# Node MLP and gated FFN: reordering the output projection against the slice mix, with per-chunk waits in the down projections

A Trainium2 kernel in raw Bass, reviewed for correctness before it was run.

## The reference

~~~python
import numpy as np
import jax
import jax.numpy as jnp
def _softmax(x, axis=-1):
    return jax.nn.softmax(x, axis=axis)
def _gelu(x):
    return jax.nn.gelu(x, approximate=True)
def _silu(x):
    return jax.nn.silu(x)
def _sigmoid(x):
    return jax.nn.sigmoid(x)
def _layernorm(x, axis=-1, eps=1e-05):
    m = jnp.mean(x, axis=axis, keepdims=True)
    v = jnp.var(x, axis=axis, keepdims=True)
    return (x - m) / jnp.sqrt(v + eps)
def _scatter_add(tgt, idx, src, axis=0):
    return tgt.at[idx].add(src)
def _segment_sum(src, seg, n):
    return jax.ops.segment_sum(src, seg, n)
kernel_name = 'mk_gps_d1_gnn_r8_7c1fde'
def setup_inputs(seed: int=0):
    np.random.seed(seed)
    _w = jnp.asarray
    def _rec_inputs():
        import jax
        import jax.numpy as jnp
        _gk = jax.random.key(seed)
        x = -6.415e-05 + 1 * jax.random.normal(jax.random.fold_in(_gk, 1), (2500, 512), jnp.float32)
        src = jax.random.randint(jax.random.fold_in(_gk, 2), (40000,), 0, 2500, jnp.int32)
        dst = jnp.minimum((2500 * jax.random.uniform(jax.random.fold_in(_gk, 3), (40000,)) ** 2.0).astype(jnp.int32), 19999)
        _o = jnp.argsort(dst, stable=True)
        src = src[_o]
        dst = dst[_o]
        edge_type_10 = jax.random.randint(jax.random.fold_in(_gk, 12), (40000,), 0, 10, jnp.int32)
        edge_weight = 0.000747931 + 0.998196 * jax.random.normal(jax.random.fold_in(_gk, 13), (40000,), jnp.float32)
        return (x, src, dst, edge_type_10, edge_weight)
    x, src, dst, edge_type_10, edge_weight = _rec_inputs()
    def _L0_gnn_setup():
        import jax, jax.numpy as jnp
        import numpy as np
        N, E, H, D, C, L = (2500, 40000, 8, 64, 512, 2)
        def layer_norm(x, g, b, eps=1e-05):
            mu = x.mean(-1, keepdims=True)
            var = ((x - mu) ** 2).mean(-1, keepdims=True)
            return (x - mu) / jnp.sqrt(var + eps) * g + b
        key = jax.random.key(seed)
        ks = jax.random.split(key, 14)
        s = 0.02
        x = jax.random.normal(ks[0], (N, C), jnp.float32)
        edge_index = jax.random.randint(ks[1], (2, E), 0, N, jnp.int32)
        edge_type = jax.random.randint(ks[2], (E,), 0, 10, jnp.int32)
        edge_repre = jax.random.normal(ks[3], (E,), jnp.float32)
        Wq = jax.random.normal(ks[4], (L, C, C), jnp.float32) * s
        Wk = jax.random.normal(ks[5], (L, C, C), jnp.float32) * s
        Wv = jax.random.normal(ks[6], (L, C, C), jnp.float32) * s
        Ws = jax.random.normal(ks[7], (L, C, C), jnp.float32) * s
        bq = jnp.zeros((L, C), jnp.float32)
        bk = jnp.zeros((L, C), jnp.float32)
        bv = jnp.zeros((L, C), jnp.float32)
        bs = jnp.zeros((L, C), jnp.float32)
        W1 = jax.random.normal(ks[8], (C, 2 * C), jnp.float32) * s
        b1 = jnp.zeros((2 * C,), jnp.float32)
        W2 = jax.random.normal(ks[9], (2 * C, C), jnp.float32) * s
        b2 = jnp.zeros((C,), jnp.float32)
        ln_g = jnp.ones((C,), jnp.float32)
        ln_b = jnp.zeros((C,), jnp.float32)
        return {'x': x, 'edge_index': edge_index, 'edge_type': edge_type, 'edge_repre': edge_repre, 'Wq': Wq, 'bq': bq, 'Wk': Wk, 'bk': bk, 'Wv': Wv, 'bv': bv, 'Ws': Ws, 'bs': bs, 'W1': W1, 'b1': b1, 'W2': W2, 'b2': b2, 'ln_g': ln_g, 'ln_b': ln_b}
    _L0_gnn_all = _L0_gnn_setup()
    _L0_gnn_in = {k: v for k, v in _L0_gnn_all.items() if k in ('Wq', 'bq', 'Wk', 'bk', 'Wv', 'bv', 'Ws', 'bs', 'W1', 'b1', 'W2', 'b2', 'ln_g', 'ln_b')}
    del _L0_gnn_all
    def _L0_mix_setup():
        import jax, jax.numpy as jnp
        import numpy as np
        DIM = 512
        HEADS = 8
        DIM_HEAD = 64
        SLICE = 32
        INNER = HEADS * DIM_HEAD
        key = jax.random.key(seed)
        ks = jax.random.split(key, 8)
        B, N = (8, 1024)
        s = 0.02
        return {'x': jax.random.normal(ks[0], (B, N, DIM), dtype=jnp.float32), 'W_in': jax.random.normal(ks[1], (DIM, INNER), dtype=jnp.float32) * s, 'b_in': jnp.zeros((INNER,), dtype=jnp.float32), 'Wq': jax.random.normal(ks[2], (DIM_HEAD, SLICE), dtype=jnp.float32) * s, 'Wk': jax.random.normal(ks[3], (DIM_HEAD, SLICE), dtype=jnp.float32) * s, 'Wv': jax.random.normal(ks[4], (DIM_HEAD, DIM_HEAD), dtype=jnp.float32) * s, 'W_out': jax.random.normal(ks[5], (INNER, DIM), dtype=jnp.float32) * s, 'b_out': jnp.zeros((DIM,), dtype=jnp.float32)}
    _L0_mix_all = _L0_mix_setup()
    _L0_mix_in = {k: v for k, v in _L0_mix_all.items() if k in ('W_in', 'b_in', 'Wq', 'Wk', 'Wv', 'W_out', 'b_out')}
    del _L0_mix_all
    def _L0_ffn_setup():
        import jax, jax.numpy as jnp
        import numpy as np
        DIM = 512
        FFN_DIM = 1408
        GROUP = 128
        EPS = 1e-05
        def _quantize_weight(w, group_size):
            o, i = w.shape
            wg = w.reshape(o, i // group_size, group_size)
            scale = jnp.mean(jnp.abs(wg), axis=-1, keepdims=True) + EPS
            wq = jnp.clip(jnp.round(wg / scale), -1.0, 1.0) * scale
            return wq.reshape(o, i)
        def _bitlinear(x, w, group_size=GROUP):
            wq = w + jax.lax.stop_gradient(_quantize_weight(w, group_size) - w)
            return jnp.einsum('bsd,fd->bsf', x, wq)
        key = jax.random.key(seed)
        k_x, k_g, k_u, k_d = jax.random.split(key, 4)
        x = jax.random.normal(k_x, (8, 512, DIM), dtype=jnp.float32)
        sd_in = 1.0 / np.sqrt(DIM)
        sd_ffn = 1.0 / np.sqrt(FFN_DIM)
        w_gate = jax.random.normal(k_g, (FFN_DIM, DIM), dtype=jnp.float32) * sd_in
        w_up = jax.random.normal(k_u, (FFN_DIM, DIM), dtype=jnp.float32) * sd_in
        w_down = jax.random.normal(k_d, (DIM, FFN_DIM), dtype=jnp.float32) * sd_ffn
        return {'x': x, 'w_gate': w_gate, 'w_up': w_up, 'w_down': w_down}
    _L0_ffn_all = _L0_ffn_setup()
    _L0_ffn_in = {k: v for k, v in _L0_ffn_all.items() if k in ('w_gate', 'w_up', 'w_down')}
    del _L0_ffn_all
    return {'x': x, 'src': src, 'dst': dst, 'edge_type_10': edge_type_10, 'edge_weight': edge_weight, 'L0_gnn_Wq': _L0_gnn_in['Wq'], 'L0_gnn_bq': _L0_gnn_in['bq'], 'L0_gnn_Wk': _L0_gnn_in['Wk'], 'L0_gnn_bk': _L0_gnn_in['bk'], 'L0_gnn_Wv': _L0_gnn_in['Wv'], 'L0_gnn_bv': _L0_gnn_in['bv'], 'L0_gnn_Ws': _L0_gnn_in['Ws'], 'L0_gnn_bs': _L0_gnn_in['bs'], 'L0_gnn_W1': _L0_gnn_in['W1'], 'L0_gnn_b1': _L0_gnn_in['b1'], 'L0_gnn_W2': _L0_gnn_in['W2'], 'L0_gnn_b2': _L0_gnn_in['b2'], 'L0_gnn_ln_g': _L0_gnn_in['ln_g'], 'L0_gnn_ln_b': _L0_gnn_in['ln_b'], 'L0_mix_W_in': _L0_mix_in['W_in'], 'L0_mix_b_in': _L0_mix_in['b_in'], 'L0_mix_Wq': _L0_mix_in['Wq'], 'L0_mix_Wk': _L0_mix_in['Wk'], 'L0_mix_Wv': _L0_mix_in['Wv'], 'L0_mix_W_out': _L0_mix_in['W_out'], 'L0_mix_b_out': _L0_mix_in['b_out'], 'L0_ffn_w_gate': _L0_ffn_in['w_gate'], 'L0_ffn_w_up': _L0_ffn_in['w_up'], 'L0_ffn_w_down': _L0_ffn_in['w_down']}
def reference(x, src, dst, edge_type_10, edge_weight, L0_gnn_Wq, L0_gnn_bq, L0_gnn_Wk, L0_gnn_bk, L0_gnn_Wv, L0_gnn_bv, L0_gnn_Ws, L0_gnn_bs, L0_gnn_W1, L0_gnn_b1, L0_gnn_W2, L0_gnn_b2, L0_gnn_ln_g, L0_gnn_ln_b, L0_mix_W_in, L0_mix_b_in, L0_mix_Wq, L0_mix_Wk, L0_mix_Wv, L0_mix_W_out, L0_mix_b_out, L0_ffn_w_gate, L0_ffn_w_up, L0_ffn_w_down):
    import jax
    import jax.numpy as jnp
    def _L0_gnn_ref(x, edge_index, edge_type, edge_repre, Wq, bq, Wk, bk, Wv, bv, Ws, bs, W1, b1, W2, b2, ln_g, ln_b):
        import jax, jax.numpy as jnp
        import numpy as np
        N, E, H, D, C, L = (2500, 40000, 8, 64, 512, 2)
        def layer_norm(x, g, b, eps=1e-05):
            mu = x.mean(-1, keepdims=True)
            var = ((x - mu) ** 2).mean(-1, keepdims=True)
            return (x - mu) / jnp.sqrt(var + eps) * g + b
        src, dst = (edge_index[0], edge_index[1])
        enc = x
        scale = 1.0 / jnp.sqrt(jnp.float32(D))
        for l in range(L):
            q = (x @ Wq[l] + bq[l]).reshape(N, H, D)
            k = (x @ Wk[l] + bk[l]).reshape(N, H, D)
            v = (x @ Wv[l] + bv[l]).reshape(N, H, D)
            a = (q[dst] * k[src]).sum(-1) * scale
            amax = jax.ops.segment_max(a, dst, num_segments=N)
            amax = jnp.where(jnp.isfinite(amax), amax, 0.0)
            e = jnp.exp(a - amax[dst])
            denom = jax.ops.segment_sum(e, dst, num_segments=N)
            alpha = e / (denom[dst] + 1e-16)
            agg = jax.ops.segment_sum(alpha[:, :, None] * v[src], dst, num_segments=N).reshape(N, C)
            x = agg + (x @ Ws[l] + bs[l]) + enc
        x = layer_norm(x, ln_g, ln_b)
        x = jax.nn.relu(x @ W1 + b1) @ W2 + b2 + x
        x = layer_norm(x, ln_g, ln_b)
        return x + enc
    def _L0_mix_ref(x, W_in, b_in, Wq, Wk, Wv, W_out, b_out):
        import jax, jax.numpy as jnp
        import numpy as np
        DIM = 512
        HEADS = 8
        DIM_HEAD = 64
        SLICE = 32
        INNER = HEADS * DIM_HEAD
        B, N, C = x.shape
        x_mid = (x @ W_in + b_in).reshape(B, N, HEADS, DIM_HEAD).transpose(0, 2, 1, 3)
        q = x_mid @ Wq
        k = x_mid @ Wk
        v = x_mid @ Wv
        q = jax.nn.softmax(q, axis=-1)
        k = jax.nn.softmax(k, axis=-2)
        kv = jnp.einsum('bhns,bhnc->bhsc', k, v)
        qkv = jnp.einsum('bhns,bhsc->bhnc', q, kv)
        qkv = qkv.transpose(0, 2, 1, 3).reshape(B, N, INNER)
        return qkv @ W_out + b_out
    def _L0_ffn_ref(x, w_gate, w_up, w_down):
        import jax, jax.numpy as jnp
        import numpy as np
        DIM = 512
        FFN_DIM = 1408
        GROUP = 128
        EPS = 1e-05
        def _quantize_weight(w, group_size):
            o, i = w.shape
            wg = w.reshape(o, i // group_size, group_size)
            scale = jnp.mean(jnp.abs(wg), axis=-1, keepdims=True) + EPS
            wq = jnp.clip(jnp.round(wg / scale), -1.0, 1.0) * scale
            return wq.reshape(o, i)
        def _bitlinear(x, w, group_size=GROUP):
            wq = w + jax.lax.stop_gradient(_quantize_weight(w, group_size) - w)
            return jnp.einsum('bsd,fd->bsf', x, wq)
        gate = _bitlinear(x, w_gate)
        up = _bitlinear(x, w_up)
        h = jax.nn.silu(gate) * up
        return _bitlinear(h, w_down)
    edge_index = jnp.stack([src, dst])
    xn = _layernorm(x, axis=-1)
    x = x + _L0_gnn_ref(xn, edge_index, edge_type_10, edge_weight, L0_gnn_Wq, L0_gnn_bq, L0_gnn_Wk, L0_gnn_bk, L0_gnn_Wv, L0_gnn_bv, L0_gnn_Ws, L0_gnn_bs, L0_gnn_W1, L0_gnn_b1, L0_gnn_W2, L0_gnn_b2, L0_gnn_ln_g, L0_gnn_ln_b) + _L0_mix_ref(xn[None], L0_mix_W_in, L0_mix_b_in, L0_mix_Wq, L0_mix_Wk, L0_mix_Wv, L0_mix_W_out, L0_mix_b_out)[0]
    x = x + _L0_ffn_ref(_layernorm(x, axis=-1)[None], L0_ffn_w_gate, L0_ffn_w_up, L0_ffn_w_down)[0]
    return x
_drawn_inputs = setup_inputs
def setup_inputs(seed=0):
    import zlib
    import numpy as np
    out = dict(_drawn_inputs(seed))
    spreads = {'L0_gnn_bq': (0.0, 2.0),
     'L0_gnn_bk': (0.0, 2.0),
     'L0_gnn_bv': (0.0, 0.658),
     'L0_gnn_bs': (0.0, 0.672),
     'L0_gnn_b1': (0.0, 1.833),
     'L0_gnn_b2': (0.0, 0.796),
     'L0_gnn_ln_g': (1.0, 0.2),
     'L0_gnn_ln_b': (0.0, 0.392),
     'L0_mix_b_in': (0.0, 0.8),
     'L0_mix_b_out': (0.0, 0.76)}
    factors = {'L0_gnn_Wq': 4.442,
     'L0_gnn_Wk': 4.323,
     'L0_mix_W_in': 8.0,
     'L0_mix_Wq': 8.0,
     'L0_mix_Wk': 8.0,
     'L0_mix_Wv': 8.0,
     'L0_mix_W_out': 8.0,
     'L0_gnn_W1': 2.992,
     'L0_ffn_w_gate': 3.365,
     'L0_ffn_w_up': 3.164,
     'L0_ffn_w_down': 3.167}
    for name, (base, spread) in spreads.items():
        noise = np.random.default_rng([zlib.crc32(name.encode()), seed]).standard_normal(out[name].shape)
        drawn = base * np.exp(spread * noise) if base else spread * noise
        out[name] = jnp.asarray(drawn.astype(out[name].dtype))
    for name, factor in factors.items():
        out[name] = (out[name] * factor).astype(out[name].dtype)
    return out
~~~

## The kernel before

This version passed the check below.

Parts that the change does not touch are left out, as marked.

~~~python
from contextlib import ExitStack
import concourse.bass as bass
from concourse import mybir
P = 128
N = 2500
C = 512
KC = C // P
H = 8
D = C // H
E = 40000
LAYERS = 2
NT = -(-N // P)
NP = NT * P
LAST = N - (NT - 1) * P
ET = -(-E // P)
EK = -(-ET // P)
CH = 16
G = -(-(ET + NT - 1) // CH)
SLOTS = CH * G
RUN = G * P
U = 16
TURNS = SLOTS // U
GN = 4
GROUPS = NT // GN
NODES = GN * P
NEG = -1e30
EPS = 1e-5
F1 = 2 * C
FFN = 1408
FK = FFN // P
SL = 32
AW = C + H
# ... lines 33 to 36 left out
ALU = mybir.AluOpType
ACT = mybir.ActivationFunctionType
AX = mybir.AxisListType
class Memory:
# ... lines 41 to 47 left out
    def sb(self, name, shape, dt=F32):
        return self.stack.enter_context(self.nc.sbuf_tensor(f"{self.prefix}_{name}", shape, dt))
    def ps(self, name, shape, dt=F32):
        return self.stack.enter_context(self.nc.psum_tensor(f"{self.prefix}_{name}", shape, dt))
    def sem(self, name):
        self.sems.append(self.nc.alloc_semaphore(f"{self.prefix}_{name}"))
# ... lines 54 to 62 left out
def one(ap):
    return ap.rearrange("p o c -> p (o c)")
def product(pe, out, left, right, start, stop):
    for n, (i, j) in enumerate(((0, 1), (1, 0), (0, 0))):
        last = pe.matmul(out, left[i], right[j], start=start and n == 0, stop=stop and n == 2)
# ... lines 68 to 79 left out
def make_constants(nc, mem, T):
# ... lines 81 to 88 left out
    with ExitStack() as stack:
# ... lines 90 to 92 left out
        with nc.Block() as block:
# ... lines 94 to 102 left out
            def _(vec):
# ... lines 104 to 110 left out
                vec.wait_ge(flipped, 1)
                vec.tensor_copy(T["of_head"][:], flip[:]).then_inc(done, 1)
            @block.tensor
            def _(pe):
                pe.wait_ge(masks, 2)
                pe.transpose(flip[:], T["head_of"][:], ident[:]).then_inc(flipped, 1)
def share_edges(nc, mem, T):
    T["full_at"] = mem.sb("full_at", [P, NT], I32)
# ... lines 119 to 126 left out
def order_edges(nc, a, T, ordered):
    with ExitStack() as stack:
        m = Memory(nc, stack, "disorder")
        R, W = 125, E // 125
# ... lines 131 to 165 left out
    with ExitStack() as stack:
        m = Memory(nc, stack, "order")
        EP = ET * P
        CHUNK = E // 10
# ... lines 170 to 179 left out
        FAR = 2 * NP
# ... lines 181 to 185 left out
        with nc.Block() as block:
# ... lines 187 to 218 left out
            def _(vec):
                with vec.If(disordered(vec)):
# ... lines 221 to 230 left out
                    def turn(t):
                        PER = 7
# ... lines 233 to 251 left out
def index_edges(nc, a, T, ordered, xn_dram):
    with ExitStack() as stack:
# ... lines 254 to 293 left out
        landed, filled, built, step_done, counted, summed, picked, placed, spread_done, turned, ends_done, ends_sum \
            = (m.sem(x) for x in ("landed", "filled", "built", "steps", "counted", "summed", "picked", "placed",
# ... lines 296 to 304 left out
        with nc.Block() as block:
# ... lines 306 to 350 left out
            def _(vec):
# ... lines 352 to 444 left out
                for n, (g, k) in enumerate(flip_groups):
                    vec.wait_ge(turned, n + 1)
                    vec.tensor_copy(seg[:, g * P:(g + k) * P], pst[n % 2][:, 0:k * P]).then_inc(copied, 1)
                vec.wait_ge(copied, len(flip_groups))
                same, first, last = T["same"], T["first"], T["last"]
                c.then(vec.memset(same[:, 0:1], NEG))
# ... lines 451 to 492 left out
def project_nodes(nc, a, T, layer, x_dram, enc_dram, k_dram, v_dram, base_dram):
    with ExitStack() as stack:
        m = Memory(nc, stack, f"proj{layer}")
        names = ("s", "k", "v", "q")
        RAW = 4
        S_, K_, V_, Q_ = range(4)
# ... lines 499 to 518 left out
        with nc.Block() as block:
            @block.sync
            def _(sp):
                for b in range(2):
                    sp.dma_start(x[:, b, :], x_dram[b * P:(b + 1) * P, :]).then_inc(x_in[b], 16)
                for j, n in enumerate(names):
                    for k in range(KC):
                        i = j * KC + k
                        if i >= RAW:
                            sp.wait_ge(w_lows, i + 1 - RAW)
                        sp.dma_start(raw[:, i % RAW, :], a[f"L0_gnn_W{n}"][layer, k * P:(k + 1) * P, :]
                                     ).then_inc(w_in[i % RAW], 16)
                    sp.dma_start(bias[:, j], a[f"L0_gnn_b{n}"][layer, :].partition_broadcast(P)).then_inc(bias_in, 16)
                def pair(t, end):
# ... lines 533 to 536 left out
                    for b in range(2):
                        if later(t):
                            sp.wait_ge(base_out[b], t * 16)
                        sp.dma_start(enc[:, b, :], enc_dram[bass.ds((t * 2 + b) * P, P), :]).then_inc(enc_in[b], 16)
                    for b in range(2):
                        sp.wait_ge(ready, t * 8 + b * 4 + S_ + 1)
                        sp.dma_start(base_dram[bass.ds((t * 2 + b) * P, P), :], enc[:, b, :]).then_inc(base_out[b], 16)
                turns_ahead(sp, T2, pair)
                for b in range(2):
                    sp.wait_ge(base_out[b], 16 * T2)
            @block.tensor
            def _(pe):
                def flip(t, b):
                    pe.wait_ge(x_in[b], t * 16 + 16)
                    for k in range(KC):
# ... lines 552 to 554 left out
                def pair(t, end):
                    for b in range(2):
# ... lines 557 to 559 left out
                        for j in range(4):
                            if later(t) or b:
                                pe.wait_ge(ready, t * 8 + b * 4 + j - 3)
                            else:
                                pe.wait_ge(w_lows, (j + 1) * KC)
                            for k in range(KC):
                                last = product(pe, psP[j][:], [xT[:, b, i, k, :] for i in range(2)],
# ... lines 567 to 591 left out
            def _(vec):
# ... lines 593 to 597 left out
                for i in range(4 * KC):
                    vec.wait_ge(w_highs, i + 1)
                    vec.tensor_tensor(w[:, 1, i, :], raw[:, i % RAW, :], w[:, 0, i, :].bitcast(F32),
                                      ALU.subtract).then_inc(w_lows, 1)
                    if i == KC - 1:
                        low(0, 0)
                vec.wait_ge(bias_in, 16 * 4)
                def pair(t, end):
                    for b in range(2):
# ... lines 607 to 609 left out
                        for j in range(4):
                            vec.wait_ge(projected, t * 8 + b * 4 + j + 1)
                            if j == S_:
                                vec.wait_ge(biased, i + 1)
                                vec.tensor_tensor(enc[:, b, :], psP[j][:], enc[:, b, :], ALU.add).then_inc(ready, 1)
                                continue
                            if later(t) and j == K_:
# ... lines 617 to 630 left out
            def _(pool):
                pool.wait_ge(bias_in, 16 * 4)
                def pair(t):
                    for b in range(2):
                        pool.wait_ge(enc_in[b], t * 16 + 16)
                        pool.tensor_tensor(enc[:, b, :], enc[:, b, :], bias[:, S_, :], ALU.add).then_inc(biased, 1)
                turns(pool, T2, pair)
def gather(pool, T, bufs, table, landed, freed, started):
# ... lines 639 to 647 left out
def score_edges(nc, a, T, layer, k_dram, scores):
    with ExitStack() as stack:
        m = Memory(nc, stack, f"score{layer}")
        h, B = U // 2, 4
        V = 2
# ... lines 653 to 666 left out
        ACT_SUMS = U // B * (B - V) * H
        def of_turn(t):
            return scores[:, bass.ds(t * U * H, U * H)].rearrange("p (j w) -> p j w", j=U // B)
        with nc.Block() as block:
# ... lines 671 to 707 left out
            def _(pe):
                def flip(batch, j):
                    pe.wait_ge(hots, batch * B + B)
                    for i in range(B):
# ... lines 712 to 764 left out
def soften(nc, T, layer, scores, weights):
    with ExitStack() as stack:
# ... lines 767 to 787 left out
        with nc.Block() as block:
# ... lines 789 to 819 left out
            def _(vec):
                c = Chain(vec, steps)
                same, first, last = T["same"], T["first"], T["last"]
                for n, (g, k) in enumerate(parts):
                    vec.wait_ge(turned, n + 1)
                    vec.tensor_copy(rows[:, g * P:(g + k) * P], pst[n % 2][:, 0:k, :].rearrange("p k e -> p (k e)")
                                    ).then_inc(in_rows, 1)
                vec.wait_ge(in_rows, len(parts))
                c.then(vec.tensor_tensor_scan(run[:], same[:, 0:RUN], rows[:], NEG, ALU.add, ALU.max))
                c.wait()
# ... lines 830 to 956 left out
def combine(nc, a, T, layer, agg, x, out_dram):
    final = layer == LAYERS - 1
    with ExitStack() as stack:
# ... lines 960 to 963 left out
        ON_POOL = 3 * GN
# ... lines 965 to 972 left out
        with nc.Block() as block:
            @block.sync
            def _(sp):
# ... lines 976 to 978 left out
                for g in range(GROUPS):
# ... lines 980 to 983 left out
                    else:
                        sp.wait_ge(done_vec, (g + 1) * GN - ON_POOL)
                    sp.dma_start(rows_of(out_dram, g), x[:, g * GN:(g + 1) * GN, :]).then_inc(stored, 16)
                sp.wait_ge(stored, 16 * GROUPS)
            @block.vector
            def _(vec):
# ... lines 990 to 1013 left out
                if final:
# ... lines 1015 to 1018 left out
                    for t in range(ON_POOL, NT):
                        vec.wait_ge(scaled_vec, t + 1 - ON_POOL)
                        vec.tensor_tensor(x[:, t, :], x[:, t, :], gb[:, 1], ALU.add).then_inc(done_vec, 1)
            @block.scalar
# ... lines 1023 to 1079 left out
def node_mlp(nc, a, T, y_dram, enc_dram, qT, folded, x3_dram, y3_dram):
    with ExitStack() as stack:
        m = Memory(nc, stack, "mlp")
        FC = F1 // P
        RAW = 4
# ... lines 1085 to 1107 left out
        (y_in, yres_in, enc_in, turned, yT_high, yT_in, hidden, h_in, hT_high, hT_in, out_done, z_in, steps, x3_done,
         y3_done) = (
            m.sem(s) for s in ("y_in", "yres_in", "enc_in", "turned", "yT_high", "yT_in", "hidden", "h_in", "hT_high",
                               "hT_in", "out_done", "z_in", "steps", "x3_done", "y3_done"))
        ln, ln3 = LayerNorm(nc, m, GN), LayerNorm(nc, m, GN, "ln3")
        halves = F1 // C
        pieces = [(a["L0_gnn_W1"][k * P:(k + 1) * P, e * C:(e + 1) * C], lambda i, k=k, e=e: w1[:, i, k, e * C:(e + 1) * C])
                  for k in range(KC) for e in range(halves)]
        W1_PIECES = len(pieces)
        pieces += [(a["L0_gnn_W2"][f * P:(f + 1) * P, :], lambda i, f=f: w2[:, i, f, :]) for f in range(FC)]
        def rows_of(dram, g):
            return dram[bass.ds(g * NODES, NODES), :].rearrange("(t p) c -> p t c", p=P)
        def over(j):
            return rowsb[:, j, :].unsqueeze(1).to_broadcast([P, GN, C])
        with nc.Block() as block:
            @block.sync
            def _(sp):
                sp.dma_start(y[:], rows_of(y_dram, 0)).then_inc(y_in, 16)
                sp.dma_start(b1[:], a["L0_gnn_b1"].rearrange("(f p) -> p f", p=P), allow_slow_non_contiguous=True
                             ).then_inc(b1_in, 16)
                for i, (rows, _part) in enumerate(pieces):
                    if i == W1_PIECES + RAW:
                        sp.wait_ge(turned, GN)
                        sp.dma_start(y[:], rows_of(y_dram, 1)).then_inc(y_in, 16)
                    if i >= RAW:
                        sp.wait_ge(w_lows, i + 1 - RAW)
                    sp.dma_start(raw[:, i % RAW, :], rows).then_inc(w_in[i % RAW], 16)
                sp.dma_start(yres[:], rows_of(y_dram, 0)).then_inc(yres_in, 16)
                sp.dma_start(enc[:], rows_of(enc_dram, 0)).then_inc(enc_in, 16)
                sp.dma_start(x[:], rows_of(a["x"], 0)).then_inc(x_in, 16)
                for j, n in enumerate(("L0_gnn_b2", "L0_gnn_ln_g", "L0_gnn_ln_b", "L0_mix_b_out")):
# ... lines 1139 to 1144 left out
                def group(g, end):
                    if later(g) and not end:
                        sp.wait_ge(turned, g * GN + GN)
                        sp.dma_start(y[:], rows_of(y_dram, g + 1)).then_inc(y_in, 16)
                    if later(g):
                        sp.wait_ge(enc_used, g)
                        sp.dma_start(enc[:], rows_of(enc_dram, g)).then_inc(enc_in, 16)
                        leave(g - 1)
                        sp.wait_ge(y3_out, g * 16)
# ... lines 1154 to 1158 left out
                        else:
                            sp.dma_start(x[:], rows_of(a["x"], g)).then_inc(x_in, 16)
                    if not end:
                        sp.wait_ge(z_in, g * GN + GN)
                        sp.dma_start(yres[:], rows_of(y_dram, g + 1)).then_inc(yres_in, 16)
                turns_ahead(sp, GROUPS, group)
                leave(GROUPS - 1)
                sp.wait_ge(x3_out, 16 * GROUPS)
                sp.wait_ge(y3_out, 16 * GROUPS)
            @block.tensor
            def _(pe):
                def flip(g, n):
                    if n == 0:
                        pe.wait_ge(y_in, g * 16 + 16)
                    if later(g) or n >= 2:
                        pe.wait_ge(yT_in, g * GN + n - 1)
                    for k in range(KC):
                        last = pe.transpose(psT[n % 2][:, k, :], y[:, n, k * P:(k + 1) * P], T["ident"][:])
                    last.then_inc(turned, 1)
                for n in range(GN):
                    flip(0, n)
                def group(g, end):
                    if not later(g):
                        pe.wait_ge(w_lows, W1_PIECES)
                    pe.wait_ge(yT_in, g * GN + GN)
                    for f in range(FC):
                        if later(g) or f >= 2:
                            pe.wait_ge(h_in, g * FC + f - 1)
                        fs = slice(f * P, (f + 1) * P)
                        for k in range(KC):
                            last = product(pe, psH[f % 2][:], [w1[:, i, k, fs] for i in range(2)],
                                           [yT[:, i, k, :] for i in range(2)], start=(k == 0), stop=(k == KC - 1))
                        last.then_inc(hidden, 1)
                    if not end:
                        flip(g + 1, 0)
                        flip(g + 1, 1)
                    pe.wait_ge(q_in, g + 1)
                    for n in range(GN):
                        if later(g) or n >= 2:
                            pe.wait_ge(enc_mixed, g * GN + n - 1)
                        for e in range(2):
                            last = pe.matmul(psX[n % 2][:], q[:, e, n * P:(n + 1) * P], folded[:, e, :],
                                             start=(e == 0), stop=(e == 1))
                        last.then_inc(mixed, 1)
                    if not later(g):
                        pe.wait_ge(w_lows, len(pieces))
                    pe.wait_ge(hT_in, g * FC + FC)
                    for n in range(GN):
                        if later(g) or n >= 2:
                            pe.wait_ge(z_in, g * GN + n - 1)
                        for f in range(FC):
                            last = product(pe, psO[n % 2][:], [hT[:, i, f, n * P:(n + 1) * P] for i in range(2)],
                                           [w2[:, i, f, :] for i in range(2)], start=(f == 0),
                                           stop=(f == FC - 1))
                        last.then_inc(out_done, 1)
                        if not end and n + 2 < GN:
                            flip(g + 1, n + 2)
                turns_ahead(pe, GROUPS, group)
            @block.scalar
            def _(act):
                def high(g, n):
                    act.wait_ge(turned, g * GN + n + 1)
                    act.copy(yT[:, 0, :, n * P:(n + 1) * P], psT[n % 2][:]).then_inc(yT_high, 1)
                def stage_q(g):
                    act.copy(q[:], qT[:, :, bass.ds(g * NODES, NODES)]).then_inc(q_in, 1)
                def part_high(i):
                    act.wait_ge(w_in[i % RAW], i // RAW * 16 + 16)
                    act.copy(pieces[i][1](0), raw[:, i % RAW, :]).then_inc(w_highs, 1)
                for i in range(W1_PIECES):
                    if i in (2, 3, 4, 5):
                        high(0, i - 2)
                    part_high(i)
                stage_q(0)
                act.wait_ge(b1_in, 16)
                act.wait_ge(ln.have_eps, 1)
                act.wait_ge(ln3.have_eps, 1)
                def group(g, end):
                    for f in range(FC):
                        act.wait_ge(hidden, g * FC + f + 1)
                        if later(g) or f >= 2:
                            act.wait_ge(hT_in, g * FC + f - 1)
                        act.activation(h[:, f % 2, :], psH[f % 2][:], ACT.Relu, bias=b1[:, f:f + 1]).then_inc(h_in, 1)
                        act.wait_ge(h_in, g * FC + f + 1)
                        act.copy(hT[:, 0, f, :], h[:, f % 2, :]).then_inc(hT_high, 1)
                        if not later(g):
                            part_high(W1_PIECES + f)
                        if later(g) and f == 2:
                            ln.root(act, g - 1)
                        if later(g) and f == 6:
                            ln3.root(act, g - 1)
                    if not end:
                        for n in range(GN):
                            high(g + 1, n)
                        act.wait_ge(mixed, g * GN + GN)
                        act.sem_inc(q_free, 1)
                        stage_q(g + 1)
# ... lines 1255 to 1258 left out
            def _(pool):
# ... lines 1260 to 1262 left out
                    pool.wait_ge(yres_in, g * 16 + 16)
                    pool.tensor_tensor(yres[:, n, :], yres[:, n, :], rowsb[:, 0, :], ALU.add).then_inc(yres_biased, 1)
                def group(g, end):
                    for f in range(FC):
                        pool.wait_ge(hT_high, g * FC + f + 1)
                        pool.tensor_tensor(hT[:, 1, f, :], h[:, f % 2, :], hT[:, 0, f, :].bitcast(F32),
                                           ALU.subtract).then_inc(hT_in, 1)
                        if later(g) and f >= FC - GN:
                            y_biased(g, f - (FC - GN))
                    if not later(g):
                        pool.wait_ge(b_in, 16 * 4)
                        for n in range(GN):
                            y_biased(0, n)
                        pool.tensor_tensor(rowsb[:, 3, :], rowsb[:, 3, :], rowsb[:, 2, :], ALU.add).then_inc(b_sum, 1)
                        pool.wait_ge(b_sum, 1)
                    pool.wait_ge(x_in, g * 16 + (32 if end else 16))
                    pool.tensor_tensor(x[:], x[:], over(3), ALU.add).then_inc(x_biased, 1)
                turns_ahead(pool, GROUPS, group)
            @block.vector
            def _(vec):
                def low(g, n):
                    vec.wait_ge(yT_high, g * GN + n + 1)
                    vec.tensor_tensor(yT[:, 1, :, n * P:(n + 1) * P], psT[n % 2][:],
                                      yT[:, 0, :, n * P:(n + 1) * P].bitcast(F32), ALU.subtract).then_inc(yT_in, 1)
                for i, (_rows, part) in enumerate(pieces):
                    if i in (2, 3, 4, 5):
                        low(0, i - 2)
                    vec.wait_ge(w_highs, i + 1)
                    vec.tensor_tensor(part(1), raw[:, i % RAW, :], part(0).bitcast(F32), ALU.subtract
                                      ).then_inc(w_lows, 1)
                vec.wait_ge(b_in, 16 * 4)
                def group(g, end):
                    c = Chain(vec, steps, g * (GN + 1))
                    if not end:
                        low(g + 1, 0)
                        low(g + 1, 1)
                    vec.wait_ge(enc_in, g * 16 + 16)
                    for n in range(GN):
                        vec.wait_ge(mixed, g * GN + n + 1)
                        vec.tensor_tensor(enc[:, n, :], psX[n % 2][:], enc[:, n, :], ALU.add).then_inc(enc_mixed, 1)
                    vec.wait_ge(yres_biased, g * GN + GN)
                    if later(g):
                        vec.wait_ge(x3_out, g * 16)
                    for n in range(GN):
                        vec.wait_ge(out_done, g * GN + n + 1)
                        vec.tensor_tensor(z[:, n, :], psO[n % 2][:], yres[:, n, :], ALU.add).then_inc(z_in, 1)
                        if not end and n + 2 < GN:
                            low(g + 1, n + 2)
                    vec.wait_ge(z_in, g * GN + GN)
                    ln.stats(vec, lambda n: z[:, n, :], g)
                    ln.scale(vec, g)
                    for n in range(GN):
                        c.then(ln.apply(vec, n, z[:, n, :], z[:, n, :]))
                    c.wait()
                    c.then(vec.tensor_tensor(z[:], z[:], over(1), ALU.mult))
                    c.wait()
                    vec.wait_ge(enc_mixed, g * GN + GN)
                    vec.tensor_tensor(z[:], z[:], enc[:], ALU.add).then_inc(enc_used, 1)
                    vec.wait_ge(enc_used, g + 1)
                    vec.wait_ge(x_biased, g + 1)
                    vec.tensor_tensor(z[:], z[:], x[:], ALU.add).then_inc(x3_done, 1)
                    vec.wait_ge(x3_done, g + 1)
                    ln3.stats(vec, lambda n: z[:, n, :], g)
                    ln3.scale(vec, g)
                    for n in range(GN):
                        ln3.apply(vec, n, x[:, n, :], z[:, n, :]).then_inc(y3_done, 1)
                turns_ahead(vec, GROUPS, group)
def project_slices(nc, a, T, xn_dram, qT, folded):
    with ExitStack() as stack:
        m = Memory(nc, stack, "slice")
        HS = H * SL
        VW = 4 * D + 1
        raw = m.sb("raw", [P, KC, C])
        w_in = m.sb("w_in", [P, 2, KC, C], F32R)
        w_out = m.sb("w_out", [P, KC, C])
        b_in = m.sb("b_in", [P, KC])
        wqkv = m.sb("wqkv", [P, 2 * (2 * SL + D)])
        x = m.sb("x", [P, GN, C])
        xT = m.sb("xT", [P, 2, KC, NODES], F32R)
        mid = m.sb("mid", [P, KC, NODES])
        q = m.sb("q", [P, GN, HS])
        qsum = m.sb("qsum", [P, GN * H])
        kall = m.sb("kall", [P, NT, HS])
        vall = m.sb("vall", [P, NT, 2, VW])
        kmax = m.sb("kmax", [P, HS])
# ... lines 1348 to 1362 left out
        with nc.Block() as block:
# ... lines 1364 to 1392 left out
            def _(pe):
                def flip(g):
                    pe.wait_ge(s["x_in"], g * 16 + 16)
                    turn_group(pe, T, x, psT, s["turned"], s["xT_in"], lambda n: g * GN + n - 1 if n >= 2 else None)
# ... lines 1397 to 1579 left out
def quantise_weights(nc, a, T, W):
    with ExitStack() as stack:
# ... lines 1582 to 1598 left out
        with nc.Block() as block:
# ... lines 1600 to 1608 left out
            def _(act):
                def sizes_and_signs(i):
                    if i >= 2:
                        act.wait_ge(ready, (i - 1) * pieces)
                    for q, at in enumerate(piece[i]):
                        act.wait_ge(landed[i][q], 16)
                        act.activation(mag[:, i % 2, at], w[:, i % 2, at], ACT.Abs).then_inc(sized, 1)
                        act.wait_ge(sized, i * pieces + q + 1)
                        act.activation(w[:, i % 2, at], w[:, i % 2, at], ACT.Sign).then_inc(signed, 1)
                def take(i):
# ... lines 1619 to 1631 left out
            def _(vec):
                c = Chain(vec, steps)
                for i in range(3):
                    for q, at in enumerate(piece[i]):
                        def over(x):
                            return x[:, i, at].unsqueeze(2).to_broadcast([P, at.stop - at.start, P])
                        vec.wait_ge(sized, i * pieces + q + 1)
                        c.then(vec.tensor_reduce(scale[:, i, at], mag[:, i % 2, at], AX.X, ALU.add))
                        c.wait()
# ... lines 1641 to 1661 left out
            def _(pool):
                for i in range(3):
                    for q, at in enumerate(piece[i]):
                        pool.wait_ge(signed, i * pieces + q + 1)
                        pool.wait_ge(chosen, i * pieces + q + 1)
                        pool.tensor_tensor(w[:, i % 2, at], w[:, i % 2, at], mag[:, i % 2, at],
                                           ALU.mult).then_inc(ready, 1)
            @block.tensor
            def _(pe):
                for i, (_s, ro, co, _t) in enumerate(sources):
                    pe.wait_ge(ready, (i + 1) * pieces)
                    wv = w[:, i % 2].rearrange("p (r c) e -> p r c e", r=ro)
                    for b in range(batches):
# ... lines 1675 to 1683 left out
def gated_ffn(nc, a, T, W, x3_dram, y3_dram, out):
    with ExitStack() as stack:
# ... lines 1686 to 1691 left out
        h = m.sb("h", [P, 2, NODES])
        hT = m.sb("hT", [P, 2, FK, NODES], F32R)
        psT = [m.ps(f"psT{i}", [P, KC, P]) for i in range(2)]
        psP = [m.ps(f"psP{i}", [P, NODES]) for i in range(KC)]
        psO = [m.ps(f"psO{i}", [P, C]) for i in range(2)]
        (y_in, res_in, turned, yT_high, yT_in, partial, scaled, added, summed, silued, multiplied, hT_high, low_vec,
         low_pool, out_done, done, stored) = (
            m.sem(s) for s in ("y_in", "res_in", "turned", "yT_high", "yT_in", "partial", "scaled", "added", "summed",
                               "silued", "multiplied", "hT_high", "low_vec", "low_pool", "out_done", "done", "stored"))
        ON_POOL = [f for f in range(FK) if f % 2 == 1]
        ON_VEC = [f for f in range(FK) if f % 2 == 0]
# ... lines 1703 to 1706 left out
        with nc.Block() as block:
# ... lines 1708 to 1718 left out
                        sp.dma_start(y[:], rows_of(y3_dram, g + 1)).then_inc(y_in, 16)
                turns_ahead(sp, GROUPS, group)
                sp.wait_ge(done, GROUPS * GN)
                r0 = (GROUPS - 1) * NODES
                sp.dma_start(out[r0:(NT - 1) * P, :].rearrange("(t p) c -> p t c", p=P), res[:, 0:GN - 1, :]
                             ).then_inc(stored, 16)
                sp.dma_start(out[(NT - 1) * P:N, :], res[0:LAST, GN - 1, :]).then_inc(stored, 16)
                sp.wait_ge(stored, 16 * (GROUPS + 1))
            @block.tensor
            def _(pe):
                def flip(g, n):
                    if n == 0:
                        pe.wait_ge(y_in, g * 16 + 16)
                    if later(g) or n >= 2:
                        pe.wait_ge(yT_in, g * GN + n - 1)
                    for k in range(KC):
                        last = pe.transpose(psT[n % 2][:, k, :], y[:, n, k * P:(k + 1) * P], T["ident"][:])
                    last.then_inc(turned, 1)
                for n in range(GN):
                    flip(0, n)
                def group(g, end):
                    pe.wait_ge(yT_in, g * GN + GN)
                    for f in range(FK):
                        for j, w in enumerate((W["gateT"], W["upT"])):
                            s = (g * FK + f) * 2 + j
                            for k in range(KC):
                                if later(g) or f or j:
                                    pe.wait_ge(scaled if k < 2 else added, 2 * s - 1 + k % 2)
                                for part in (1, 0):
                                    last = pe.matmul(psP[k][:], w[:, k, f * P:(f + 1) * P], yT[:, part, k, :],
                                                     start=(part == 1), stop=(part == 0))
                                last.then_inc(partial, 1)
                    def down(n):
                        if later(g) or n >= 2:
                            pe.wait_ge(done, g * GN + n - 1)
                        for f in range(FK):
                            last = product(pe, psO[n % 2][:], [hT[:, i, f, n * P:(n + 1) * P] for i in range(2)],
                                           [W["downT"][:, i, f, :] for i in range(2)], start=(f == 0),
                                           stop=(f == FK - 1))
                        last.then_inc(out_done, 1)
                    if not end:
                        flip(g + 1, 0)
                        flip(g + 1, 1)
                    pe.wait_ge(low_vec, (g + 1) * len(ON_VEC))
                    pe.wait_ge(low_pool, (g + 1) * len(ON_POOL))
                    for n in range(GN):
                        down(n)
                        if not end and n + 2 < GN:
                            flip(g + 1, n + 2)
                turns_ahead(pe, GROUPS, group)
            @block.scalar
            def _(act):
                def high(g, n):
                    act.wait_ge(turned, g * GN + n + 1)
                    act.copy(yT[:, 0, :, n * P:(n + 1) * P], psT[n % 2][:]).then_inc(yT_high, 1)
                for n in range(GN):
                    high(0, n)
                def scale(g, f, j):
                    if later(g) or f >= 2:
                        act.wait_ge(multiplied, before(g, f))
                    for k in range(2):
                        act.wait_ge(partial, ((g * FK + f) * 2 + j) * KC + k + 1)
                        act.activation(sums[:, f % 2, j, k, :], psP[k][:], ACT.Copy,
                                       scale=W["means"][:, j, f * KC + k:f * KC + k + 1]).then_inc(scaled, 1)
                def smooth(g, f):
                    act.wait_ge(summed, (g * FK + f) * 2 + 1)
                    act.activation(silu[:, f % 2, :], sums[:, f % 2, 0, 0, :], ACT.Silu).then_inc(silued, 1)
                def round_h(g, f):
                    act.wait_ge(multiplied, g * FK + f + 1)
                    act.copy(hT[:, 0, f, :], h[:, f % 2, :]).then_inc(hT_high, 1)
                def group(g, end):
                    for f in range(FK + 1):
                        if f < FK:
                            scale(g, f, 0)
                        if f:
                            smooth(g, f - 1)
                        if f < FK:
                            scale(g, f, 1)
                        if f:
                            round_h(g, f - 1)
                    if not end:
# ... lines 1800 to 1803 left out
            def _(pool):
# ... lines 1805 to 1808 left out
                def group(g):
                    for f in range(FK + 1):
                        for j in range(2):
                            if f < FK:
                                total(g, f, j)
                        if f - 1 in ON_POOL:
                            pool.wait_ge(hT_high, g * FK + f)
                            pool.tensor_tensor(hT[:, 1, f - 1, :], h[:, (f - 1) % 2, :], hT[:, 0, f - 1, :].bitcast(F32),
                                               ALU.subtract).then_inc(low_pool, 1)
                turns(pool, GROUPS, group)
            @block.vector
            def _(vec):
# ... lines 1821 to 1835 left out
                def multiply(g, f):
                    vec.wait_ge(silued, g * FK + f + 1)
                    vec.wait_ge(summed, (g * FK + f) * 2 + 2)
                    if later(g) or f >= 2:
                        vec.wait_ge(hT_high, before(g, f))
                        user = f - 2 if f >= 2 else FK - 1 - f
                        if user in ON_POOL:
                            vec.wait_ge(low_pool, (g if f >= 2 else g - 1) * len(ON_POOL) + ON_POOL.index(user) + 1)
                        else:
                            vec.wait_ge(low_vec, (g if f >= 2 else g - 1) * len(ON_VEC) + ON_VEC.index(user) + 1)
                    vec.tensor_tensor(h[:, f % 2, :], silu[:, f % 2, :], sums[:, f % 2, 1, 0, :],
                                      ALU.mult).then_inc(multiplied, 1)
                def group(g, end):
                    for f in range(FK + 1):
# ... lines 1850 to 1855 left out
                        if f - 1 in ON_VEC:
                            vec.wait_ge(hT_high, g * FK + f)
                            vec.tensor_tensor(hT[:, 1, f - 1, :], h[:, (f - 1) % 2, :], hT[:, 0, f - 1, :].bitcast(F32),
                                              ALU.subtract).then_inc(low_vec, 1)
                    if not end:
                        low(g + 1, 0)
                        low(g + 1, 1)
                    vec.wait_ge(res_in, g * 16 + 16)
                    for n in range(GN):
                        vec.wait_ge(out_done, g * GN + n + 1)
                        vec.tensor_tensor(res[:, n, :], psO[n % 2][:], res[:, n, :], ALU.add).then_inc(done, 1)
                        if not end and n + 2 < GN:
                            low(g + 1, n + 2)
                turns_ahead(vec, GROUPS, group)
def gps_layer(nc, a, out):
    with ExitStack() as whole:
        kept = Memory(nc, whole, "kept")
        T = {}
        xn, k, v, base, x1, y1, x3, y3 = (nc.dram_tensor(n, (NP, C), F32).ap() for n in (
            "xn_rows", "k_rows", "v_rows", "base_rows", "x1_rows", "y1_rows", "x3_rows", "y3_rows"))
        make_constants(nc, kept, T)
        with ExitStack() as edges:
            share_edges(nc, Memory(nc, edges, "edges"), T)
            ordered = [nc.dram_tensor(n, (ET * P, 1), I32).ap() for n in ("ordered_dst", "ordered_src")]
# ... lines 1880 to 1901 left out
        W = {"gateT": kept.sb("gateT", [P, KC, FFN], F32R), "upT": kept.sb("upT", [P, KC, FFN], F32R),
# ... lines 1903 to 1905 left out
def kernel(**inputs):
# ... lines 1907 to 1911 left out
    for name in inputs:
# ... lines 1913 to 1915 left out
        aps[name] = nc.dram_tensor(name, arrays[name].shape, mybir.dt.from_np(arrays[name].dtype),
                                   kind="ExternalInput").ap()
    out = nc.dram_tensor("out", (N, C), F32, kind="ExternalOutput").ap()
# ... lines 1919 to 1921 left out
~~~

## The change

The tensor engine should begin each second-layer product as soon as its first hidden chunk has been split into high and low parts, instead of waiting for all chunks. In `node_mlp` the W2 product moves ahead of the small slice-mix product, and the vector engine takes its two evacuation loops in the same new order. In `gated_ffn` the two whole-group waits before the down projection become one wait per chunk inside the first `down(0)` pass. The arithmetic is unchanged; the aim is to shorten the tensor engine's idle time between the two layers.

~~~diff
--- before.py
+++ after.py
@@ -1191,29 +1191,30 @@
                         last.then_inc(hidden, 1)
                     if not end:
                         flip(g + 1, 0)
                         flip(g + 1, 1)
+                    if not later(g):
+                        pe.wait_ge(w_lows, len(pieces))
+                    for n in range(GN):
+                        if later(g) or n >= 2:
+                            pe.wait_ge(z_in, g * GN + n - 1)
+                        for f in range(FC):
+                            if n == 0:
+                                pe.wait_ge(hT_in, g * FC + f + 1)
+                            last = product(pe, psO[n % 2][:], [hT[:, i, f, n * P:(n + 1) * P] for i in range(2)],
+                                           [w2[:, i, f, :] for i in range(2)], start=(f == 0),
+                                           stop=(f == FC - 1))
+                        last.then_inc(out_done, 1)
+                        if not end and n + 2 < GN:
+                            flip(g + 1, n + 2)
                     pe.wait_ge(q_in, g + 1)
                     for n in range(GN):
                         if later(g) or n >= 2:
                             pe.wait_ge(enc_mixed, g * GN + n - 1)
                         for e in range(2):
                             last = pe.matmul(psX[n % 2][:], q[:, e, n * P:(n + 1) * P], folded[:, e, :],
                                              start=(e == 0), stop=(e == 1))
                         last.then_inc(mixed, 1)
-                    if not later(g):
-                        pe.wait_ge(w_lows, len(pieces))
-                    pe.wait_ge(hT_in, g * FC + FC)
-                    for n in range(GN):
-                        if later(g) or n >= 2:
-                            pe.wait_ge(z_in, g * GN + n - 1)
-                        for f in range(FC):
-                            last = product(pe, psO[n % 2][:], [hT[:, i, f, n * P:(n + 1) * P] for i in range(2)],
-                                           [w2[:, i, f, :] for i in range(2)], start=(f == 0),
-                                           stop=(f == FC - 1))
-                        last.then_inc(out_done, 1)
-                        if not end and n + 2 < GN:
-                            flip(g + 1, n + 2)
                 turns_ahead(pe, GROUPS, group)
             @block.scalar
             def _(act):
                 def high(g, n):
@@ -1295,20 +1296,20 @@
                     c = Chain(vec, steps, g * (GN + 1))
                     if not end:
                         low(g + 1, 0)
                         low(g + 1, 1)
-                    vec.wait_ge(enc_in, g * 16 + 16)
-                    for n in range(GN):
-                        vec.wait_ge(mixed, g * GN + n + 1)
-                        vec.tensor_tensor(enc[:, n, :], psX[n % 2][:], enc[:, n, :], ALU.add).then_inc(enc_mixed, 1)
                     vec.wait_ge(yres_biased, g * GN + GN)
                     if later(g):
                         vec.wait_ge(x3_out, g * 16)
                     for n in range(GN):
                         vec.wait_ge(out_done, g * GN + n + 1)
                         vec.tensor_tensor(z[:, n, :], psO[n % 2][:], yres[:, n, :], ALU.add).then_inc(z_in, 1)
                         if not end and n + 2 < GN:
                             low(g + 1, n + 2)
+                    vec.wait_ge(enc_in, g * 16 + 16)
+                    for n in range(GN):
+                        vec.wait_ge(mixed, g * GN + n + 1)
+                        vec.tensor_tensor(enc[:, n, :], psX[n % 2][:], enc[:, n, :], ALU.add).then_inc(enc_mixed, 1)
                     vec.wait_ge(z_in, g * GN + GN)
                     ln.stats(vec, lambda n: z[:, n, :], g)
                     ln.scale(vec, g)
                     for n in range(GN):
@@ -1751,17 +1752,19 @@
                     def down(n):
                         if later(g) or n >= 2:
                             pe.wait_ge(done, g * GN + n - 1)
                         for f in range(FK):
+                            if n == 0 and f in ON_VEC:
+                                pe.wait_ge(low_vec, g * len(ON_VEC) + ON_VEC.index(f) + 1)
+                            if n == 0 and f in ON_POOL:
+                                pe.wait_ge(low_pool, g * len(ON_POOL) + ON_POOL.index(f) + 1)
                             last = product(pe, psO[n % 2][:], [hT[:, i, f, n * P:(n + 1) * P] for i in range(2)],
                                            [W["downT"][:, i, f, :] for i in range(2)], start=(f == 0),
                                            stop=(f == FK - 1))
                         last.then_inc(out_done, 1)
                     if not end:
                         flip(g + 1, 0)
                         flip(g + 1, 1)
-                    pe.wait_ge(low_vec, (g + 1) * len(ON_VEC))
-                    pe.wait_ge(low_pool, (g + 1) * len(ON_POOL))
                     for n in range(GN):
                         down(n)
                         if not end and n + 2 < GN:
                             flip(g + 1, n + 2)
~~~

## The check

The check is the build for the chip, then a run in the instruction-level simulator with its race detector on. The run must end, and the outputs must be finite and agree with the reference within bounds. The ways it can end:

A. it passes
B. a data race: two accesses to the same memory (SBUF, PSUM or DRAM) that nothing orders, a PSUM bank conflict among them
C. a semaphore race: a wait that different increments can meet, or an increment or clear that is not ordered with a wait and can change what the wait sees
D. deadlock or hang: instructions wait on each other for ever, whether the build finds the cycle, the simulator stops, or the run times out
E. NaN or inf turns up in an output or on the way
F. wrong values: finite, but they differ from the reference by more than the check allows
G. a read of memory that was never written or still holds another tile's data, or an access out of bounds
H. the build refuses the kernel: no space, an operand or instruction that the hardware rules do not allow, or a check of the builder such as low-precision accumulation
I. the chip stops the program with an error

## The review, before the run

**hT in `node_mlp` (act and pool write, PE reads).** For n == 0 the PE runs `pe.wait_ge(hT_in, g * FC + f + 1)` before chunk f. Only pool increments `hT_in`, once per f in order, so g\*8+f+1 names exactly chunk f of group g. Pool first waits `hT_high` at the same count, so act's high half is ordered too. Passes n = 1..3 follow n = 0, which ended at g\*8+8, the old threshold. The next group's writes of hT need `hidden` from PE products issued after this group's W2 products, as before.

**hT in `gated_ffn`.** FK = 11 gives `ON_VEC` six chunks and `ON_POOL` five. Each engine increments its semaphore in ascending f. The last thresholds are g\*6+6 and g\*5+5, the old `(g + 1) * len(...)`. Every f is in one list, so no chunk goes unwaited. The producers need only gate and up partials that the PE issued before `down`.

**Cycle through act.** Act runs `high(g + 1, n)` for four n, then `act.wait_ge(mixed, g * GN + GN)`, and `mixed` now comes last on the PE. The highs need flips 2 and 3, which sit in the W2 loop after n = 0 and n = 1. Flip 2 needs `yT_in` ≥ (g+1)\*4+1 and flip 3 needs (g+1)\*4+2. Vector supplies both with `low(g + 1, 0)` and `low(g + 1, 1)` before its z loop. All four highs therefore finish without `mixed`.

**Cycle through vector.** W2 pass n = 2 needs `z_in` g\*4+1 and n = 3 needs g\*4+2. The z loop needs `out_done`, `yres_biased`, `x3_out` and, for its `low` calls, `yT_high`, and none of these needs the mix of this group. Mix n = 2, 3 then need `enc_mixed` g\*4+1 and g\*4+2, from a vector loop that now follows z. Had only one engine been reordered, the two would have blocked on each other; both were.

**Layer-norm handshake.** `ln.root(act, g - 1)` runs at f == 2 of act's next group, so vector waits in `ln.scale` until the PE starts that group's hidden products. The PE gets there after mix n = 3, which needs only two `enc_mixed` increments. That loop stands before `ln.stats`, so the path is open. `yT_in` for the next group is also complete by then, inside the z loop.

**SP queue.** Group g's `enc` load needs `enc_used` g. `leave(g - 1)` supplies `x3_out`, and the next `yres` load needs `z_in` g\*4+4. Vector now waits `x3_out` before `enc_in`. Both rest on group g-1's vector work, so swapping them closes no loop.

**PSUM.** psT, psH, psX and psO are two banks each, eight in all. psX[0] is reused at `enc_mixed` ≥ g\*4-1 (n = 2 of the last group) and psX[1] at g\*4. psO has the same counts on `z_in`. The flips between W2 passes write psT, so no other group opens in an accumulating psO bank. Waiting between matmuls of one accumulation leaves its bits alone. In `gated_ffn` psP, psT and psO are separate, so an early `down(0)` touches no bank still being drained.

**q.** Act restages q only after all four mixes of the group, and the PE waits `q_in` g+1. This is unchanged.

**enc, z, yres.** `vec.wait_ge(z_in, g * GN + GN)` still precedes `ln.stats`, and the `enc_mixed` wait still precedes z + enc. SP refills `yres` only after all four z additions.

**First and last groups.** The `w_lows` wait depends on vector's piece loop, which depends on act's `part_high(W1_PIECES + f)`, which needs only hidden products already issued. In the last group the flips are skipped on both sides.

**Builder and numerics.** No tensor or shape changes, and the product order within each sum is the same. The new register-valued waits resemble the many already in the FFN loop.

The place that deserves the least trust is act's wait on `mixed` before the next group, now that the mix ends the PE's group. The trace above closes it.

A 93%, B 2%, C 1%, D 2%, E 0.3%, F 0.7%, G 0.3%, H 0.5%, I 0.2%.

Forecast: A

## The result

The version failed with a data race.

~~~text
RaceCondition: Single-core race (core 0)
WRITE(mlp_z) without proper synchronization with prior op READ(mlp_z) which is DVE instruction #4129, but this WRITE is only synchronized with DVE instructions through #4128.
Prior Instruction I-19133 : DVE TensorScalarPtr wait:S[mlp_ln3_have_mv]>=4 out=[dt.float32@mlp_x_set:[[2048, 128], [1, 512]]] in=[dt.float32@mlp_z_set:[[2048, 128], [1, 512]], dt.float32@mlp_ln3_mv_set:[[8, 128], [1, 1]], dt.float32@mlp_ln3_rstd_set:[[4, 128], [1, 1]]] op0=AluOpType.subtract reverse0=False op1=AluOpType.mult reverse1=False apply_transpose=False is_tensor_scalar_addr=False is_scalar_tensor_tensor=False is_tensor_tensor_scan=False negate_second_output=False  update:S[mlp_y3_done]++1
Current Instruction I-19165 : DVE TensorTensor wait:S[mlp_out_done]>=R[DVE_tmp_19162] out=[dt.float32@mlp_z_set:[[2048, 128], [1, 512]]] in=[dt.float32@mlp_psO0_set:[[512, 128], [1, 512]], dt.float32@mlp_yres_set:[[2048, 128], [1, 512]]] op=AluOpType.add  update:S[mlp_z_in]++1
~~~

## The repair

A later version passed the same check. Against the failing version:

~~~diff
--- before.py
+++ after.py
@@ -1294,18 +1294,19 @@
                 vec.wait_ge(b_in, 16 * 4)
                 def group(g, end):
                     c = Chain(vec, steps, g * (GN + 1))
                     if not end:
                         low(g + 1, 0)
                         low(g + 1, 1)
                     vec.wait_ge(yres_biased, g * GN + GN)
                     if later(g):
                         vec.wait_ge(x3_out, g * 16)
+                        vec.wait_ge(y3_done, g * GN)
                     for n in range(GN):
                         vec.wait_ge(out_done, g * GN + n + 1)
                         vec.tensor_tensor(z[:, n, :], psO[n % 2][:], yres[:, n, :], ALU.add).then_inc(z_in, 1)
                         if not end and n + 2 < GN:
                             low(g + 1, n + 2)
                     vec.wait_ge(enc_in, g * 16 + 16)
                     for n in range(GN):
                         vec.wait_ge(mixed, g * GN + n + 1)
                         vec.tensor_tensor(enc[:, n, :], psX[n % 2][:], enc[:, n, :], ALU.add).then_inc(enc_mixed, 1)
~~~

## Why

The fault lies in `node_mlp`, in the order of the vector engine's two evacuation loops. At the end of group g-1 the vector engine runs `ln3.apply(vec, n, x[:, n, :], z[:, n, :]).then_inc(y3_done, 1)` for four tiles, and each reads `z`. In group g it overwrites `z` with `vec.tensor_tensor(z[:, n, :], psO[n % 2][:], yres[:, n, :], ALU.add).then_inc(z_in, 1)`. Both run on the vector engine, and the detector does not take program order on one engine as proof that the earlier read has completed.

Before the change, order came by way of the mix loop, and nothing said so. PE issued mix n = 2 and 3 only after `pe.wait_ge(enc_mixed, g * GN + n - 1)`, that is g\*4+1 and g\*4+2. Those increments come from vector additions of group g, which follow all four `ln3.apply` reads in vector order. The vector engine then waited on `mixed` up to g\*4+4 before its first write of `z`. That round trip proved the reads complete.

The change moves the mix after the `z` loop on both engines, so the round trip now comes too late. The waits left before the first write do not replace it:

- `x3_out` covers the store of `z`. It should rest on `x3_done`, which precedes the `ln3` reads; `leave` is not printed, but the tool's count ends before the apply.
- `yres_biased` rests on the `yres` load issued after `z_in` of group g-1, which is earlier still, and on pool's `hT_high` waits, which reach no further than `out_done` does.
- `out_done` at g\*4+1 rests on `hT_in`. That reaches back through `ln3.root(act, g - 1)` at f == 6, which can at most depend on instructions before the applies.
- `yT_high`, inside the two `low` calls, rests on act's copies after that `ln3.root` and on flips whose `yT_in` counts were reached before `ln.stats` of group g-1.

The tool says the write is synchronised only through DVE #4128, while the read is #4129. The write reads `mlp_psO0`, so n is 0 or 2. It is n = 0: PE's pass n = 2 waits `z_in` g\*4+1, and in a group that is not the last, `flip(g + 1, 2)` already waits for `low(g + 1, 0)` before pass n = 1. The overlapping read is then the apply of tile 0. Its literal wait value of 4 fits group 0, and the write's register wait fits a later trip.

In the last group there are no flips or lows, and pass n = 1 waits only `z_in` g\*4. By the same reasoning the write with n = 1 is unordered there too (not run; the detector stopped at the first).

The repair adds `vec.wait_ge(y3_done, g * GN)` under `if later(g)`. Each group increments `y3_done` four times, so g\*4 is reached exactly when the last `ln3.apply` of group g-1 has completed. It stands before all four writes, so it covers n = 0 and the last group's n = 1. This is a real completion wait and cures the missing order. It adds no cycle, because the increments come from earlier vector instructions.

Nothing else differs between the failing version and the passing one. The PE reorder, the per-chunk `hT_in` waits and the `gated_ffn` waits stay as they were and passed, so they are sound under this check. `LayerNorm`, `leave` and `turns_ahead` are left out, so which instruction #4128 is cannot be read off.

## On a chip

Probably no harm, but this is not settled. The Trainium skill's page "VectorE: DVE Perf Modes" describes the pipeline emptying between vector operations and reports measured stale data between two instructions only for a read after a write; here a write follows a read, with three more applies, two `low` instructions (in groups other than the last) and a wait on PE in between. The same page says the drain is no visibility fence and that an operation not held starts earlier, and no chip run is shown.

## The review in hindsight

The step that went wrong is the paragraph "**enc, z, yres.**", which says "`vec.wait_ge(z_in, g * GN + GN)` still precedes `ln.stats`, and the `enc_mixed` wait still precedes z + enc." It checked that writes of `z` finish before reads in the same group. It never asked what completes the last reads of `z` in group g-1 before the first write in group g.

On the SP queue the review judged the swap of `x3_out` and `enc_in` only for deadlock ("swapping them closes no loop"). It also used the `enc_mixed` g\*4+1 and g\*4+2 handshake only to rule out a cycle, though that same handshake had been the ordering edge now lost.

The printed code showed this. The last readers of `z` increment `y3_done`, and no vector line waits on it. The same function waits on its own vector increments elsewhere, as in `vec.wait_ge(enc_used, g + 1)` and `vec.wait_ge(x3_done, g + 1)`, so at those places program order alone was not relied on. Listing the waits left before the first `z` write would have shown that none is seen to reach past `ln3.apply`, with `x3_out` alone open because `leave` is not printed. The findings on `hT`, the PSUM banks, the cycles and `gated_ffn` agree with the repaired run.

## What to carry to other kernels

When a loop is moved, list the orderings its semaphores gave to other buffers, not only to its own operands: a round trip through another engine may be the only proof that earlier instructions completed. For each buffer reused across trips, name the wait that covers the previous trip's last reader on each engine and every DMA that reads it, even when reader and writer are on the same engine. A semaphore that covers a DMA's read of the buffer does not by itself cover a later compute read. Checking a reorder for deadlock does not check it for lost ordering.
